# A change to a kernel

A Trainium2 kernel in Tile for eight cores. Each change is traced through the code before it is run; then its result is given, and at the end why.

## The inputs

From the reference program:

~~~python
kernel_name = 'mk_sandwich_d1_jaxref_r4_d6cbc8'
~~~

The reference program's inputs, by name, type and shape, before any split over the cores:

~~~text
L0_attn_x: bfloat16 [4, 1024, 256]
L0_attn_W_in: bfloat16 [512, 256]
L0_attn_conv_w: bfloat16 [256, 3]
L0_attn_W_x: bfloat16 [96, 256]
L0_attn_W_dt: bfloat16 [256, 64]
L0_attn_b_dt: bfloat16 [256]
L0_attn_A_log: bfloat16 [256, 16]
L0_attn_D_param: bfloat16 [256]
L0_attn_W_C: bfloat16 [256, 16]
L0_attn_W_out: bfloat16 [256, 256]
L0_ffn_gate_w: bfloat16 [8, 256]
L0_ffn_W1: bfloat16 [8, 256, 1024]
L0_ffn_b1: bfloat16 [8, 1024]
L0_ffn_W2: bfloat16 [8, 1024, 256]
L0_ffn_b2: bfloat16 [8, 256]
L0_ffn_sW1: bfloat16 [256, 1024]
L0_ffn_sb1: bfloat16 [1024]
L0_ffn_sW2: bfloat16 [1024, 256]
L0_ffn_sb2: bfloat16 [256]
~~~

## The kernel

This version passes the check below.

~~~python
from concourse import mybir
import concourse.bass as bass
from concourse.replica_groups import get_hbm_peer, logical_to_physical_core_id
from concourse.kernels.custom_comms.operand import get_peer_info
from concourse.libnrt import PhysicalAddress
F32 = mybir.dt.float32
BF = mybir.dt.bfloat16
ALU = mybir.AluOpType
AF = mybir.ActivationFunctionType
POOL = mybir.EngineType.Pool
ENG = mybir.EngineType
T, D, N, R, H, F, E = 1024, 256, 16, 64, 256, 1024, 8
L = 512
NCH = T // L
HL = L // 2
TB = HL // 128
C = 96
EPS = 1e-5
DTEPS = 1e-5
def input_shard_spec():
    return {
        "L0_attn_x": (("core_a", "core_b"), None, None),
        "L0_attn_W_dt": ("hbm", None),
        "L0_attn_b_dt": ("hbm",),
        "L0_attn_A_log": ("hbm", None),
        "L0_attn_D_param": ("hbm",),
        "L0_attn_W_C": ("hbm", None),
    }
def rank_pa(arm, r):
    base = arm.logical - arm.logical % 8
    phys = logical_to_physical_core_id(base + r, arm.node_id_4)
    return PhysicalAddress.from_phys(phys % 128, node_id=arm.node_id_4)
def kernel(tc, ins, outs):
    nc = tc.nc
    from contextlib import ExitStack
    with ExitStack() as ctx:
        _body(ctx, tc, nc, ins, outs)
def _body(ctx, tc, nc, ins, outs):
    I = lambda n: ins["L0_attn_" + n]
    G = lambda n: ins["L0_ffn_" + n]
    V, S, P_, PE = nc.vector, nc.scalar, nc.gpsimd, nc.tensor
    cst = ctx.enter_context(tc.sbuf_pool(name="cst", bufs=1))
    drm = ctx.enter_context(tc.tile_pool(name="drm", bufs=1, space=bass.MemoryType.DRAM))
    wk = ctx.enter_context(tc.sbuf_pool(name="wk", bufs=2))
    ps = ctx.enter_context(tc.psum_pool(name="ps", bufs=1))
    def psum(tag, shape, dt=F32):
        return ps.tile(shape, dt, name=tag, tag=tag, bufs={"w": 4, "bx": 2, "ss": 1, "acc": 1}[tag])
    spid = nc.sync.partition_id()
    sh = spid % 2
    x = I("x")[0]
    xt = wk.tile([128, 8, D], BF, name="xt", tag="p4", bufs=4)
    xv = x.rearrange("(j p) d -> p j d", p=128)
    nc.sync.dma_start(out=xt[:, 0:3], in_=xv[:, 0:3])
    nc.scalar.dma_start(out=xt[:, 3:5], in_=xv[:, 3:5])
    win = cst.tile([128, 4, D], BF, name="win")
    Win = I("W_in")
    cw = cst.tile([128, 2, 3], BF, name="cw")
    wxd = cst.tile([64, D], BF, name="wxd")
    wxb = cst.tile([16, D], BF, name="wxb")
    wxc = cst.tile([16, D], BF, name="wxc")
    wdt = cst.tile([128, R], BF, name="wdt")
    wc = cst.tile([128, N], BF, name="wc")
    vec = cst.tile([128, 2], BF, name="vec")
    alog = cst.tile([128, N], BF, name="alog")
    gw = cst.tile([8, H], BF, name="gw")
    nc.sync.dma_start(out=cw[:], in_=I("conv_w").rearrange("(k p) j -> p k j", p=128))
    nc.scalar.dma_start(out=win[:], in_=Win.rearrange("(k p) d -> p k d", p=128))
    wout = cst.tile([128, 2, D], BF, name="wout")
    nc.scalar.dma_start(out=wout[:], in_=I("W_out").rearrange("(k p) d -> p k d", p=128))
    nc.scalar.dma_start(out=alog[:], in_=I("A_log")[:, :])
    nc.sync.dma_start(out=wdt[:], in_=I("W_dt")[:, :])
    nc.sync.dma_start(out=wc[:], in_=I("W_C")[:, :])
    nc.sync.dma_start(out=wxd[:], in_=I("W_x")[0:64, :])
    nc.scalar.dma_start(out=wxb[:], in_=I("W_x")[64:80, :])
    nc.sync.dma_start(out=wxc[:], in_=I("W_x")[80:96, :])
    nc.sync.dma_start(out=gw[:], in_=G("gate_w")[:, :])
    with nc.allow_non_contiguous_dma(reason="per-partition vectors"):
        nc.sync.dma_start(out=vec[:, 0:1], in_=I("b_dt")[:].rearrange("(p o) -> p o", o=1))
        nc.sync.dma_start(out=vec[:, 1:2], in_=I("D_param")[:].rearrange("(p o) -> p o", o=1))
    nc.sync.dma_start(out=xt[:, 5:8], in_=xv[:, 5:8])
    xres = cst.tile([128, NCH, TB, D], BF, name="xres")
    for c in range(NCH):
        nc.sync.dma_start(
            out=xres[:, c],
            in_=x[bass.ds(sh * HL + c * L, HL), :].rearrange("(j p) d -> p j d", p=128))
    yr = cst.tile([128, NCH, HL], BF, name="yr")
    b1 = cst.tile([8, E, 128], BF, name="b1")
    nc.sync.dma_start(out=b1[:], in_=G("b1").rearrange("e (k f) -> k e f", k=8))
    sb1 = cst.tile([8, 128], BF, name="sb1")
    nc.sync.dma_start(out=sb1[:], in_=G("sb1").rearrange("(k f) -> k f", k=8))
    b2 = cst.tile([8, H], BF, name="b2")
    nc.sync.dma_start(out=b2[0:8], in_=G("b2")[:, :])
    sb2 = cst.tile([1, H], BF, name="sb2")
    nc.sync.dma_start(out=sb2[:], in_=G("sb2").rearrange("(o f) -> o f", o=1))
    sw1 = cst.tile([128, 2, F], BF, name="sw1")
    nc.sync.dma_start(out=sw1[:], in_=G("sW1").rearrange("(k p) f -> p k f", p=128))
    sw2 = cst.tile([128, 8, H], BF, name="sw2")
    nc.sync.dma_start(out=sw2[:], in_=G("sW2").rearrange("(k p) f -> p k f", p=128))
    big = drm.tile([NCH, 128, 8, TB, D], BF, name="big")
    w1 = cst.tile([128, E, 2, F], BF, name="w1")
    w2 = cst.tile([128, E, 8, H], BF, name="w2")
    def load_experts(es, after=None):
        for e in es:
            for dst, src in ((w1[:, e], G("W1")[e].rearrange("(k p) f -> p k f", p=128)),
                             (w2[:, e], G("W2")[e].rearrange("(k p) f -> p k f", p=128))):
                d = nc.sync.dma_start(out=dst, in_=src)
                if after is not None:
                    tc.add_manual_dep(d.ins, after.ins.name,
                                      mybir.DependencyInfo(mybir.DependencyClass.Sync, mybir.DependencyReason.DATA),
                                      reason="keeps the queues free for the exchange")
    load_experts(range(4))
    ident = cst.tile([128, 128], BF, name="ident")
    xnT = wk.tile([128, 2, T + 2], BF, name="xnT", tag="xnT", bufs=1)
    mhalf = cst.tile([128, 8], F32, name="mhalf")
    tri = cst.tile([128, 128], BF, name="tri")
    ones = cst.tile([128, 128], BF, name="ones")
    io = cst.tile([128, C], F32, name="io")
    iob = cst.tile([128, C], BF, name="iob")
    sl = cst.tile([128, N], BF, name="sl")
    mv = cst.tile([128, 8, 2], F32, name="mv")
    rs = cst.tile([128, 8], F32, name="rs")
    cwf = cst.tile([128, 2, 3], F32, name="cwf")
    dg = cst.tile([128, 2, 3, 128], BF, name="dg")
    wcv = wk.tile([128, 2, 2, 3, 128], BF, name="wcv", tag="Pm", bufs=1)
    wdtT = cst.tile([64, 128], BF, name="wdtT")
    wcT = cst.tile([16, 128], BF, name="wcT")
    wbg = cst.tile([128, 48], BF, name="wbg")
    wbT = wbg[:, 0:32].rearrange("p (k n) -> p k n", k=2)
    gT = wbg[:, 32:48].rearrange("p (k n) -> p k n", k=2)
    wdc = cst.tile([128, 2, 2, 128], BF, name="wdc")
    vecf = cst.tile([128, 2], F32, name="vecf")
    xs = cst.tile([128, 2, T], BF, name="xs")
    sp = cst.tile([128, T], F32, name="sp")
    sz = cst.tile([128, NCH, TB, D], BF, name="sz")
    wzT = cst.tile([128, 2, D], BF, name="wzT")
    woT = cst.tile([128, 2, D], BF, name="woT")
    gsn = cst.tile([128, 8], F32, name="gsn")
    bT = cst.tile([128, 72], F32, name="bT")
    sb1T = bT[:, 64:72]
    def ln_stats(in_ap, mv_ap):
        st = wk.tile([128, 6], F32, name="st", tag="st", bufs=8)
        V.bn_stats(out=st[:], in_=in_ap)
        V.bn_aggr(out=mv_ap, in_=st[:])
    def rstd(out_ap, var_ap, eps=EPS):
        w = out_ap.shape[1]
        ve = wk.tile([128, 8], F32, name="ve", tag="ve", bufs=4)
        P_.tensor_scalar(out=ve[:, 0:w], in0=var_ap, scalar1=eps, scalar2=None, op0=ALU.add)
        P_.tensor_tensor(out=out_ap, in0=ve[:, 0:w], in1=mhalf[:, 0:w], op=ALU.pow)
    def attn_xn(lo_, hi_):
        for j in range(lo_, hi_):
            V.tensor_scalar(out=xt[:, j], in0=xt[:, j], scalar1=mv[:, j, 0:1], scalar2=rs[:, j:j + 1],
                            op0=ALU.subtract, op1=ALU.mult)
    def attn_tr(lo_, hi_, copy=None):
        j = lo_
        while j < hi_:
            w = min(2, hi_ - j)
            pt = psum("w", [128, 2, 256])
            for hb in range(2):
                for i in range(w):
                    PE.matmul(pt[:, hb, i * 128:(i + 1) * 128], xt[:, j + i, hb * 128:(hb + 1) * 128], ident[:],
                              start=True, stop=True)
            (copy or S.copy)(xnT[:, :, 1 + j * 128:1 + (j + w) * 128], pt[:, :, 0:w * 128])
            j += w
    na = cst.tile([128, N], F32, name="na")
    nab = cst.tile([128, N], F32, name="nab")
    def xs_mm(pt, c, k, lo_=0, hi_=6):
        for i in range(lo_, hi_):
            hb, j = i // 3, i % 3
            PE.matmul(pt[:], wcv[:, hb, k, j], xnT[:, hb, c * L + j:c * L + j + L], start=i == 0, stop=i == 5)
    def tanh_(pt):
        e_ = wk.tile([128, 512], F32, name="sil", tag="f2k", bufs=4)
        S.activation(e_[:], pt[:], AF.Tanh)
        return e_
    def silu_mult(out, pt, e_):
        V.scalar_tensor_tensor(out=out, in0=e_, scalar=1.0, in1=pt, op0=ALU.add, op1=ALU.mult)
    def dt_mm(c):
        pt = psum("w", [128, 512])
        for k in range(2):
            PE.matmul(pt[:], wdc[:, k, 0], xs[:, k, c * L:(c + 1) * L], start=k == 0, stop=k == 1)
        return pt
    def tr_weight(src, dst, sc):
        pt = psum("bx", [128, 512])
        for hb in range(2):
            for k in range(2):
                PE.matmul(pt[:, hb * 256 + k * 128:hb * 256 + (k + 1) * 128], src(k, hb), ident[:], start=True, stop=True)
        return lambda: S.activation(dst[:], pt[:].rearrange("p (h e) -> p h e", h=2), AF.Copy, scale=sc)
    def z_mm(c):
        pt = psum("w", [128, 512])
        for tb in range(TB):
            for hb in range(2):
                PE.matmul(pt[:, tb * 256:(tb + 1) * 256],
                          xnT[:, hb, bass.ds(ph * HL + (1 + c * L + tb * 128), 128)],
                          wzT[:, hb], start=hb == 0, stop=hb == 1)
        return pt
    out_v = outs[0].rearrange("b (c h j p) d -> p b h c j d", c=NCH, h=2, p=128)
    out_w = outs[0].rearrange("b (c q p) d -> p b c q d", c=NCH, p=128)
    Ans = {}
    Us = {}
    def exps(c, lo_=0, hi_=N):
        for n in range(lo_, hi_):
            An = Ans[c, n] = wk.tile([128, L], F32, name="An", tag="An", bufs=16)
            S.activation(An[:], sp[:, c * L:(c + 1) * L], AF.Exp, bias=nab[:, n:n + 1], scale=na[:, n:n + 1])
    def prep_b(c):
        pt = psum("w", [128, 512])
        for q in range(L // 128):
            for k in range(2):
                PE.matmul(pt[:, q * 16:(q + 1) * 16], xs[:, k, c * L + q * 128:c * L + (q + 1) * 128], wbT[:, k],
                          start=k == 0, stop=k == 1)
        return pt
    def prep_b2(c, pt):
        bt = wk.tile([128, L // 128, N], BF, name="bt", tag="bt", bufs=2)
        V.tensor_copy(bt[:], pt[:, 0:(L // 128) * 16].rearrange("p (q n) -> p q n", n=N))
        Us[c, "bt"] = bt
    def prep_u(c):
        u = wk.tile([128, L], BF, name="u", tag="u", bufs=1)
        V.scalar_tensor_tensor(out=u[:], in0=sp[:, c * L:(c + 1) * L], scalar=DTEPS, in1=xs[:, bass.ds(vh, 1), c * L:(c + 1) * L].rearrange("p o t -> p (o t)"),
                               op0=ALU.add, op1=ALU.mult)
        pt = psum("w", [128, 512])
        for q in range(L // 128):
            PE.matmul(pt[:, q * 128:(q + 1) * 128], u[:, q * 128:(q + 1) * 128], ident[:], start=True, stop=True)
        uT = wk.tile([128, L // 128, 128], BF, name="uT", tag="uT", bufs=2)
        Us[c, "uT"] = uT
        (V.tensor_copy if c == 0 else S.copy)(uT[:], pt[:].rearrange("p (q d) -> p q d", d=128))
    def prep_c(c):
        pt = psum("w", [128, 512])
        for k in range(2):
            PE.matmul(pt[:], wdc[:, k, 1], xs[:, k, c * L:(c + 1) * L], start=k == 0, stop=k == 1)
        cb = wk.tile([128, L], BF, name="cb", tag="cb", bufs=2)
        S.copy(cb[:], pt[:])
        Us[c, "cb"] = cb
    def diag(c, n):
        if (c, "dg", n) in Us:
            return
        dgb = Us[c, "dg", n] = wk.tile([128, L // 128, 128], BF, name="dgb", tag="dgb", bufs=4)
        P_.affine_select(out=dgb[:], in_=Us[c, "bt"][:, :, n:n + 1].to_broadcast([128, L // 128, 128]),
                         compare_op=ALU.is_equal, fill=0.0, base=0,
                         pattern=[[0, L // 128], [-1, 128]], channel_multiplier=1)
    def heat(pt, k):
        for _ in range(k):
            PE.matmul(pt[:], ident[:], xnT[:, 0, 0:512], start=True, stop=True)
    def bx_mm(c, n, hot=None):
        diag(c, n)
        bx = Us[c, "bx", n] = psum("bx", [128, L])
        heat(bx, 1 if hot is None else hot)
        for q in range(L // 128):
            PE.matmul(bx[:, q * 128:(q + 1) * 128], Us[c, "uT"][:, q], Us[c, "dg", n][:, q], start=True, stop=True)
    def scan_pe(c, n, ss, hot=None):
        def acc():
            PE.matmul(ss[:], ident[:], Us.pop((c, "sn", n))[:], start=n == 0, stop=n == N - 1)
        if n == N - 1:
            acc()
        if n + 2 < N:
            bx_mm(c, n + 2, hot)
        elif c + 1 < NCH:
            bx_mm(c + 1, n + 2 - N, hot)
        if n < N - 1:
            acc()
    def scan_dve(c, n):
        sn = Us[c, "sn", n] = wk.tile([128, L], BF, name="sn", tag="sn", bufs=3)
        Us["last"] = V.tensor_tensor_scan(out=sn[:], data0=Ans[c, n][:], data1=Us[c, "bx", n][:],
                             initial=0.0 if c == 0 else sl[:, n:n + 1], op0=ALU.mult, op1=ALU.add)
        if n + 3 < N:
            diag(c, n + 3)
        elif c + 1 < NCH:
            diag(c + 1, n + 3 - N)
        if c + 1 < NCH:
            P_.tensor_copy(sl[:, n:n + 1], sn[:, L - 1:L])
    def scan_y(c, ss):
        cs = slice(c * L, (c + 1) * L)
        cb = Us[c, "cb"]
        t1 = wk.tile([128, L], F32, name="t1", tag="f2k", bufs=4)
        V.tensor_tensor(out=t1[:], in0=ss[:], in1=cb[:], op=ALU.mult)
        y = wk.tile([128, L], BF, name="y", tag="y", bufs=2)
        V.scalar_tensor_tensor(out=y[:], in0=xs[:, bass.ds(vh, 1), cs].rearrange("p o t -> p (o t)"), scalar=vecf[:, 1:2], in1=t1[:], op0=ALU.mult, op1=ALU.add)
        return y
    def route(c, y, st):
        x1 = wk.tile([128, TB, H], F32, name="x1", tag="x1", bufs=2)
        hi = wk.tile([128, TB, H], BF, name="hi", tag="hi", bufs=2)
        xh = wk.tile([128, TB, H], BF, name="xh", tag="xh", bufs=1)
        lo = wk.tile([128, TB, H], BF, name="lo", tag="lo", bufs=1)
        gt = wk.tile([128, TB, H], F32, name="gt", tag="f2k", bufs=4)
        mv1 = wk.tile([128, 2, TB, 2], F32, name="mv1", tag="mv1", bufs=2)
        rs1 = wk.tile([128, 2, TB], F32, name="rs1", tag="rs1", bufs=2)
        pt = psum("w", [128, 512])
        if c == 0:
            heat(pt, 4)
        for tb in range(TB):
            PE.matmul(pt[:, tb * 256:(tb + 1) * 256], y[:, bass.ds(ph * HL + tb * 128, 128)], woT[:, bass.ds(ph, 1)].rearrange("p o d -> p (o d)"), start=True, stop=False)
            PE.matmul(pt[:, tb * 256:(tb + 1) * 256], yr[:, c, tb * 128:(tb + 1) * 128], woT[:, bass.ds(1 - ph, 1)].rearrange("p o d -> p (o d)"), start=False, stop=True)
        yield "proj"
        V.tensor_tensor(out=gt[:], in0=pt[:].rearrange("p (j d) -> p j d", j=TB), in1=sz[:, c], op=ALU.mult)
        for tb in range(TB):
            ln_stats(gt[:, tb], mv1[:, 0, tb])
        rstd(rs1[:, 0], mv1[:, 0, :, 1])
        yield "ln1"
        for tb in range(TB):
            V.tensor_scalar(out=gt[:, tb], in0=gt[:, tb], scalar1=mv1[:, 0, tb, 0:1], scalar2=rs1[:, 0, tb:tb + 1],
                            op0=ALU.subtract, op1=ALU.mult)
        V.tensor_tensor(out=xh[:], in0=gt[:], in1=xres[:, c], op=ALU.add)
        V.tensor_tensor(out=x1[:], in0=gt[:], in1=xres[:, c], op=ALU.add)
        xT = wk.tile([128, 2, 2, HL], BF, name="xT", tag="xT", bufs=1)
        def transp(src, dst, hot=0):
            pt = psum("w", [128, 512])
            if c == 0:
                heat(pt, hot)
            for hb in range(2):
                for tb in range(TB):
                    o = hb * HL + tb * 128
                    PE.matmul(pt[:, o:o + 128], src[:, tb, hb * 128:(hb + 1) * 128], ident[:], start=True, stop=True)
            S.copy(dst, pt[:].rearrange("p (k t) -> p k t", k=2))
        transp(xh, xT[:, 0], 6)
        V.tensor_tensor(out=lo[:], in0=x1[:], in1=xh[:], op=ALU.subtract)
        yield "xh"
        transp(lo, xT[:, 1], 1)
        for tb in range(TB):
            ln_stats(x1[:, tb], mv1[:, 1, tb])
        rstd(rs1[:, 1], mv1[:, 1, :, 1])
        yield "lo"
        pl = psum("w", [128, 512])
        for tb in range(TB):
            i = 0
            for src in range(2):
                for hb in range(2):
                    PE.matmul(pl[:, tb * 8:(tb + 1) * 8], xT[:, src, hb, tb * 128:(tb + 1) * 128], gT[:, hb],
                              start=i == 0, stop=i == 3)
                    i += 1
        for tb in range(TB):
            V.tensor_scalar(out=hi[:, tb], in0=x1[:, tb], scalar1=mv1[:, 1, tb, 0:1], scalar2=rs1[:, 1, tb:tb + 1],
                            op0=ALU.subtract, op1=ALU.mult)
        hT = wk.tile([128, 2, HL], BF, name="hT", tag="hT", bufs=2)
        transp(hi, hT[:], 0)
        st["hT"] = hT
        lg = wk.tile([128, TB, E], F32, name="lg", tag="lg", bufs=2)
        for tb in range(TB):
            V.scalar_tensor_tensor(out=lg[:, tb], in0=gsn[:], scalar=mv1[:, 1, tb, 0:1], in1=pl[:, tb * 8:(tb + 1) * 8],
                                   op0=ALU.mult, op1=ALU.add)
        m8 = wk.tile([128, TB, 8], F32, name="m8", tag="m8", bufs=2)
        i8 = wk.tile([128, TB, 8], mybir.dt.uint16, name="i8", tag="i8", bufs=2)
        for tb in range(TB):
            V.max(out=m8[:, tb], in_=lg[:, tb])
            V.max_index(out=i8[:, tb], in_max=m8[:, tb], in_values=lg[:, tb])
        mk = wk.tile([128, 2, TB, E], F32, name="mk", tag="mk", bufs=2)
        mb = wk.tile([128, TB, E], BF, name="mb", tag="mb", bufs=2)
        V.tensor_tensor(out=mk[:], in0=io[:, 0:8].unsqueeze(1).unsqueeze(1).to_broadcast([128, 2, TB, E]),
                        in1=i8[:, :, 0:2].rearrange("p j k -> p k j").unsqueeze(3).to_broadcast([128, 2, TB, E]), op=ALU.is_equal)
        V.tensor_tensor(out=mb[:], in0=mk[:, 0], in1=mk[:, 1], op=ALU.add)
        yield "mb"
        pp = psum("w", [128, 512])
        if c == 0:
            heat(pp, 1)
        for tb in range(TB):
            PE.matmul(pp[:, tb * 8:(tb + 1) * 8], tri[:], mb[:, tb], start=True, stop=tb == 0)
            for q in range(tb):
                PE.matmul(pp[:, tb * 8:(tb + 1) * 8], ones[:], mb[:, q], start=False, stop=q == tb - 1)
        for tb in range(TB):
            PE.matmul(pp[:, TB * 8:TB * 8 + 8], ones[:], mb[:, tb], start=tb == 0, stop=tb == TB - 1)
        yield "pp"
        big_ = wk.tile([128, TB, E], F32, name="big_", tag="big_", bufs=2)
        V.tensor_scalar(out=big_[:], in0=mb[:], scalar1=-1024.0, scalar2=1024.0, op0=ALU.mult, op1=ALU.add)
        pos = wk.tile([128, TB, E], F32, name="pos", tag="pos", bufs=2)
        V.tensor_tensor(out=pos[:], in0=pp[:, 0:TB * 8].rearrange("p (j e) -> p j e", e=E), in1=big_[:], op=ALU.add)
        Pm = wk.tile([128, TB, E, C], BF, name="Pm", tag="Pm", bufs=1)
        posb = wk.tile([128, TB, E], BF, name="posb", tag="posb", bufs=2)
        V.tensor_copy(posb[:], pos[:])
        for hf in range(2):
            V.tensor_tensor(
                out=Pm[:, :, 4 * hf:4 * hf + 4], in0=iob[:].unsqueeze(1).unsqueeze(1).to_broadcast([128, TB, 4, C]),
                in1=posb[:, :, 4 * hf:4 * hf + 4].unsqueeze(3).to_broadcast([128, TB, 4, C]), op=ALU.is_equal)
        yield "pm"
        xg = wk.tile([128, 2, E, C], BF, name="xg", tag="xg", bufs=2)
        for hf in range(2):
            for hb in range(2):
                pt = psum("w", [128, 512])
                if c == 0 and hf == 0 and hb == 0:
                    heat(pt, 4)
                for tb in range(TB):
                    PE.matmul(pt[:, 0:4 * C], hi[:, tb, hb * 128:(hb + 1) * 128], Pm[:, tb, 4 * hf:4 * hf + 4],
                              start=tb == 0, stop=tb == TB - 1)
                (V.tensor_copy if hb and c else S.copy)(xg[:, hb, 4 * hf:4 * hf + 4], pt[:, 0:4 * C].rearrange("p (e c) -> p e c", e=4))
        df = wk.tile([128, TB], F32, name="df", tag="df", bufs=2)
        V.tensor_tensor(out=df[:], in0=m8[:, :, 0], in1=m8[:, :, 1], op=ALU.subtract)
        V.tensor_tensor(out=df[:], in0=df[:], in1=rs1[:, 1], op=ALU.mult)
        wa = wk.tile([128, TB, 2], F32, name="wa", tag="wa", bufs=2)
        th = wk.tile([128, TB], F32, name="th", tag="th", bufs=2)
        S.activation(th[:], df[:], AF.Tanh, scale=0.5)
        V.tensor_scalar(out=wa[:, :, 0], in0=th[:], scalar1=0.5, scalar2=0.5, op0=ALU.mult, op1=ALU.add)
        V.tensor_scalar(out=wa[:, :, 1], in0=th[:], scalar1=-0.5, scalar2=0.5, op0=ALU.mult, op1=ALU.add)
        wt = wk.tile([128, TB, E], F32, name="wt", tag="wt", bufs=2)
        wtb = wk.tile([128, TB, E], BF, name="wtb", tag="wtb", bufs=2)
        for tb in range(TB):
            V.tensor_scalar(out=mk[:, 0, tb], in0=mk[:, 0, tb], scalar1=wa[:, tb, 0:1], scalar2=None, op0=ALU.mult)
            V.scalar_tensor_tensor(out=wtb[:, tb], in0=mk[:, 1, tb], scalar=wa[:, tb, 1:2], in1=mk[:, 0, tb],
                                   op0=ALU.mult, op1=ALU.add)
        cmx = wk.tile([1, 1], mybir.dt.int32, name="cmx", tag="cmx", bufs=2)
        V.tensor_reduce(out=cmx[:], in_=pp[0:1, TB * 8:TB * 8 + 8], op=ALU.max, axis=mybir.AxisListType.X)
        st.update(x1=x1, xg=xg, Pm=Pm, wtb=wtb, hi=hi, posb=posb, cmx=cmx)
    def shared_units(c, st):
        u = []
        st["sg"] = sg = {}
        def w1u(f2):
            if f2 == 0:
                sg["t"] = wk.tile([128, 8, HL], BF, name="sg", tag="p4", bufs=4)
            pt = psum("w", [128, 512])
            for f in range(2):
                fb = 2 * f2 + f
                for hb in range(2):
                    PE.matmul(pt[:, f * HL:(f + 1) * HL], sw1[:, hb, fb * 128:(fb + 1) * 128], st["hT"][:, hb],
                              start=hb == 0, stop=hb == 1)
            for f in range(2):
                fb = 2 * f2 + f
                S.activation(sg["t"][:, fb], pt[:, f * HL:(f + 1) * HL], AF.Gelu, bias=sb1T[:, fb:fb + 1])
        def w2u(tb, fh):
            if tb == 0 and fh == 0:
                st["accp"] = psum("acc", [128, TB, H])
                PE.matmul(st["accp"][:], ones[0:1, :], sb2[:].unsqueeze(1).to_broadcast([1, TB, H]), start=True, stop=False)
            for fb in range(4 * fh, 4 * fh + 4):
                PE.matmul(st["accp"][:, tb], sg["t"][:, fb, tb * 128:(tb + 1) * 128], sw2[:, fb], start=False, stop=False)
        return ([(0.55, lambda f2=f2: w1u(f2)) for f2 in range(4)], [(0.55, lambda tb=tb, fh=fh: w2u(tb, fh)) for tb in range(TB) for fh in range(2)])
    def expert_units(c, st):
        hgs, yss = {}, {}
        def slotw():
            pw = psum("w", [128, 512])
            for e in range(E):
                for tb in range(TB):
                    PE.matmul(pw[0:C, e * 8:e * 8 + 8], st["Pm"][:, tb, e], st["wtb"][:, tb, 0:8], start=tb == 0, stop=tb == TB - 1)
            ws = st["ws"] = wk.tile([C, E * 8], F32, name="ws", tag="ws", bufs=2)
            S.copy(ws[:], pw[0:C, 0:E * 8])
        def b2u():
            pw = psum("w", [128, 512])
            for tb in range(TB):
                PE.matmul(pw[0:8, tb * 128:(tb + 1) * 128], st["wtb"][:, tb], ident[:], start=True, stop=True)
            wtT = wk.tile([8, HL], BF, name="wtT", tag="wtT", bufs=2)
            S.copy(wtT[:], pw[0:8, 0:HL])
            st["wtT"] = wtT
        def b2m():
            for tb in range(TB):
                PE.matmul(st["accp"][:, tb], st["wtT"][:, tb * 128:(tb + 1) * 128], b2[:], start=False, stop=False)
        def smu(e2):
            if e2 == 0:
                st["Sm"] = wk.tile([C, E, HL], BF, name="Sm", tag="p4", bufs=4)
            pt = psum("w", [128, 512])
            for e in range(2):
                for tb in range(TB):
                    o = e * HL + tb * 128
                    PE.matmul(pt[0:C, o:o + 128], st["Pm"][:, tb, 2 * e2 + e], ident[:], start=True, stop=True)
            (S.copy if c == 0 else V.tensor_copy)(st["Sm"][:, 2 * e2:2 * e2 + 2], pt[0:C, :].rearrange("p (e t) -> p e t", e=2))
        def A(e, f4):
            if f4 == 0:
                hgs[e] = wk.tile([128, 8, C], BF, name="hg", tag="hg", bufs=2)
            hg = hgs[e]
            pt = psum("w", [128, 512])
            pb = c == 0 and f4 == 1 and e in (2, 4, 6, 7)
            if pb:
                PE.matmul(pt[:, 0:4 * C], b1[:, e], ident[0:8, 4 * f4:4 * f4 + 4].unsqueeze(2).to_broadcast([8, 4, C]),
                          start=True, stop=False)
            for f in range(4):
                fb = 4 * f4 + f
                for hb in range(2):
                    PE.matmul(pt[:, f * C:(f + 1) * C], w1[:, e, hb, fb * 128:(fb + 1) * 128], st["xg"][:, hb, e],
                              start=hb == 0 and not pb, stop=hb == 1 and (f == 3 or not pb))
            if pb:
                S.activation(hg[:, 4 * f4:4 * f4 + 4], pt[:, 0:4 * C].rearrange("p (f c) -> p f c", f=4), AF.Gelu)
                return
            if c == 0:
                for f in range(4):
                    q = e * 8 + 4 * f4 + f
                    S.activation(hg[:, 4 * f4 + f], pt[:, f * C:(f + 1) * C], AF.Gelu, bias=bT[:, q:q + 1])
                return
            hp = wk.tile([128, 4, C], F32, name="hp", tag="f2k", bufs=4)
            V.tensor_tensor(out=hp[:], in0=pt[:, 0:4 * C].rearrange("p (f c) -> p f c", f=4), op=ALU.add,
                            in1=bT[:, e * 8 + 4 * f4:e * 8 + 4 * f4 + 4].unsqueeze(2).to_broadcast([128, 4, C]))
            S.activation(hg[:, 4 * f4:4 * f4 + 4], hp[:], AF.Gelu)
        pys = {}
        def B0(e):
            py = pys[e] = psum("w", [128, 512])
            for fb in range(4):
                PE.matmul(py[0:C, 0:H], hgs[e][:, fb], w2[:, e, fb], start=fb == 0, stop=False)
        def B(e):
            py = pys[e]
            for fb in range(4, 8):
                PE.matmul(py[0:C, 0:H], hgs[e][:, fb], w2[:, e, fb], start=False, stop=fb == 7)
            ys = yss[e] = wk.tile([C, H], BF, name="ys", tag="ys", bufs=2)
            S.activation(ys[:], py[0:C, 0:H], AF.Copy, scale=st["ws"][:, e * 9:e * 9 + 1])
        def Dm(e):
            for tb in range(TB):
                PE.matmul(st["accp"][:, tb], st["Sm"][:, e, tb * 128:(tb + 1) * 128], yss[e][:], start=False,
                          stop=e == E - 1 and tb == TB - 1)
        u = {}
        for e in range(E):
            u["A%d0" % e] = (0.45, lambda e=e: A(e, 0))
            u["A%d1" % e] = (0.45, lambda e=e: A(e, 1))
            u["b%d" % e] = (0.55, lambda e=e: B0(e))
            u["B%d" % e] = (0.55, lambda e=e: B(e))
            u["D%d" % e] = (0.3, lambda e=e: Dm(e))
        for e2 in range(4):
            u["S%d" % e2] = (0.3, lambda e2=e2: smu(e2))
        u["W"] = (0.5, slotw)
        u["T"] = (0.2, b2u)
        u["b"] = (0.2, b2m)
        u["O"] = (0.5, lambda: overflow(c, st))
        return u
    class Fill:
        def __init__(self):
            self.q = []
        def __call__(self, us):
            while self.q and us > 0.2:
                cost, fn = self.q.pop(0)
                fn()
                us -= cost
    def overflow(c, st):
        cnt = nc.values_load(st["cmx"][0:1, 0:1], min_val=0, max_val=HL)
        with tc.If(cnt > C, preferred_fallthrough_block=False):
            with tc.For_i(0, E) as e:
                for r in range(1, -(-HL // C)):
                    posr = wk.tile([128, TB], BF, name="posr", tag="posr", bufs=1)
                    V.tensor_scalar(out=posr[:].unsqueeze(2), in0=st["posb"][:, :, bass.ds(e, 1)], scalar1=float(-r * C), scalar2=None,
                                    op0=ALU.add)
                    Pr = wk.tile([128, TB, C], BF, name="Pr", tag="lo", bufs=1)
                    V.tensor_tensor(out=Pr[:], in0=iob[:].unsqueeze(1).to_broadcast([128, TB, C]),
                                    in1=posr[:].unsqueeze(2).to_broadcast([128, TB, C]), op=ALU.is_equal)
                    pt = psum("w", [128, 512])
                    for hb in range(2):
                        for tb in range(TB):
                            PE.matmul(pt[:, hb * C:(hb + 1) * C], st["hi"][:, tb, hb * 128:(hb + 1) * 128], Pr[:, tb],
                                      start=tb == 0, stop=tb == TB - 1)
                    xr = wk.tile([128, 2, C], BF, name="xr", tag="xr", bufs=1)
                    V.tensor_copy(xr[:], pt[:, 0:2 * C].rearrange("p (k c) -> p k c", k=2))
                    pt = psum("w", [128, 512])
                    for tb in range(TB):
                        PE.matmul(pt[0:C, tb * 128:(tb + 1) * 128], Pr[:, tb], ident[:], start=True, stop=True)
                    for tb in range(TB):
                        PE.matmul(pt[0:C, HL:HL + 8], Pr[:, tb], st["wtb"][:, tb], start=tb == 0, stop=tb == TB - 1)
                    Sr = wk.tile([C, HL], BF, name="Sr", tag="xh", bufs=1)
                    wr = wk.tile([C, 8], F32, name="wr", tag="wr", bufs=1)
                    V.tensor_copy(Sr[:], pt[0:C, 0:HL])
                    V.tensor_copy(wr[:], pt[0:C, HL:HL + 8])
                    wr1 = wk.tile([C, 1], F32, name="wr1", tag="wr1", bufs=1)
                    V.tensor_copy(wr1[:], wr[:, bass.ds(e, 1)])
                    hg = wk.tile([128, 8, C], BF, name="hgo", tag="hgo", bufs=1)
                    for f4 in range(2):
                        pt = psum("w", [128, 512])
                        for f in range(4):
                            fb = 4 * f4 + f
                            for hb in range(2):
                                PE.matmul(pt[:, f * C:(f + 1) * C],
                                          w1[:, bass.ds(e, 1), hb, fb * 128:(fb + 1) * 128].rearrange("p o f -> p (o f)"),
                                          xr[:, hb], start=hb == 0, stop=hb == 1)
                        hp = wk.tile([128, 4, C], F32, name="hp", tag="f2k", bufs=4)
                        V.tensor_tensor(out=hp[:], in0=pt[:, 0:4 * C].rearrange("p (f c) -> p f c", f=4), op=ALU.add,
                                        in1=bT[:, bass.ds(e * 8 + 4 * f4, 4)].unsqueeze(2).to_broadcast([128, 4, C]))
                        S.activation(hg[:, 4 * f4:4 * f4 + 4], hp[:], AF.Gelu)
                    py = psum("w", [128, 512])
                    for fb in range(8):
                        PE.matmul(py[0:C, 0:H], hg[:, fb], w2[:, bass.ds(e, 1), fb].rearrange("p o f -> p (o f)"),
                                  start=fb == 0, stop=fb == 7)
                    ys = wk.tile([C, H], BF, name="yso", tag="u", bufs=1)
                    S.activation(ys[:], py[0:C, 0:H], AF.Copy, scale=wr1[:])
                    for tb in range(TB):
                        PE.matmul(st["accp"][:, tb], Sr[:, tb * 128:(tb + 1) * 128], ys[:], start=False, stop=False)
    def final(c, st):
        x1, acc = st["x1"], [st["accp"][:, tb] for tb in range(TB)]
        mv2 = wk.tile([128, TB, 2], F32, name="mv2", tag="mv2", bufs=2)
        rs2 = wk.tile([128, TB], F32, name="rs2", tag="rs2", bufs=2)
        ob = wk.tile([128, TB, H], BF, name="ob", tag="ob", bufs=2)
        of = wk.tile([128, TB, H], F32, name="of", tag="f2k", bufs=4)
        st["ob"] = ob
        for tb in range(TB):
            ln_stats(acc[tb], mv2[:, tb])
        rstd(rs2[:], mv2[:, :, 1])
        yield
        for tb in range(TB):
            V.tensor_scalar(out=of[:, tb], in0=acc[tb], scalar1=mv2[:, tb, 0:1], scalar2=rs2[:, tb:tb + 1],
                            op0=ALU.subtract, op1=ALU.mult)
            V.tensor_tensor(out=ob[:, tb], in0=of[:, tb], in1=x1[:, tb], op=ALU.add)
    def exchange(cc, send_y, send_o):
        for arm in tc.SwitchCoreId([POOL], n=128):
            r = arm.logical % 8
            h = r & 1
            if send_y is not None:
                c, y = send_y
                p = get_hbm_peer(arm.pa)
                cc.remote_dma(yr[:, c], y[:, (1 - h) * HL:(2 - h) * HL], remote_sem=cc.sems[c], pid=p.peer_pid,
                              routing_id=p.peer_routing_id, dma_engine_mask=p.peer_dma_mask)
            if send_o is not None:
                c, ob = send_o
                sem = cc.sems[NCH + c]
                if r != 0:
                    p = get_peer_info(arm.pa, rank_pa(arm, 0))
                    cc.remote_dma(big[c, :, r], ob[:], remote_sem=sem, pid=p.peer_pid,
                                  routing_id=p.peer_routing_id, dma_engine_mask=p.peer_dma_mask)
                else:
                    tot = sum(bin(get_peer_info(rank_pa(arm, q), arm.pa).peer_dma_mask).count("1") for q in range(1, 8))
                    cc.wait_inc(sem, tot, acquire=[big[c, :, 1:]])
        if send_y is not None:
            cc.wait_inc(cc.sems[send_y[0]], 16, acquire=[yr[:, send_y[0]]])
    def final_last(c, st):
        x1, acc = st["x1"], [st["accp"][:, tb] for tb in range(TB)]
        mv2 = wk.tile([128, TB, 2], F32, name="mv2", tag="mv2", bufs=2)
        rs2 = wk.tile([128, TB], F32, name="rs2", tag="rs2", bufs=2)
        nb = wk.tile([128, 1], F32, name="nb", tag="nb", bufs=1)
        ob = st["ob"] = wk.tile([128, TB, H], BF, name="ob", tag="ob", bufs=2)
        of = wk.tile([128, TB, H], F32, name="of", tag="f2k", bufs=4)
        ln_stats(acc[0], mv2[:, 0])
        rstd(rs2[:, 0:1], mv2[:, 0:1, 1])
        ln_stats(acc[1], mv2[:, 1])
        rstd(rs2[:, 1:2], mv2[:, 1:2, 1])
        V.tensor_scalar(out=of[:, 0], in0=acc[0], scalar1=mv2[:, 0, 0:1], scalar2=rs2[:, 0:1], op0=ALU.subtract, op1=ALU.mult)
        V.tensor_tensor(out=ob[:, 0], in0=of[:, 0], in1=x1[:, 0], op=ALU.add)
        V.scalar_tensor_tensor(out=nb[:], in0=mv2[:, 1, 0:1], scalar=-1.0, in1=rs2[:, 1:2], op0=ALU.mult, op1=ALU.mult)
        S.activation(of[:, 1], acc[1], AF.Identity, bias=nb[:], scale=rs2[:, 1:2])
        yield
        V.tensor_tensor(out=ob[:, 1], in0=of[:, 1], in1=x1[:, 1], op=ALU.add)
    def send_block(cc, c, ob, tb):
        for arm in tc.SwitchCoreId([POOL], n=128):
            r = arm.logical % 8
            sem = cc.sems[NCH + c + tb]
            if r != 0:
                p = get_peer_info(arm.pa, rank_pa(arm, 0))
                cc.remote_dma(big[c, :, r, tb], ob[:, tb], remote_sem=sem, pid=p.peer_pid,
                              routing_id=p.peer_routing_id, dma_engine_mask=p.peer_dma_mask)
            else:
                tot = sum(bin(get_peer_info(rank_pa(arm, q), arm.pa).peer_dma_mask).count("1") for q in range(1, 8))
                cc.wait_inc(sem, tot, acquire=[big[c, :, 1:, tb]])
    def store_block(c, ob, tb):
        o = outs[0].rearrange("b (c h j p) d -> c j p b h d", c=NCH, h=2, p=128)[c, tb]
        v = big[c, :, :, tb].rearrange("p (b h) d -> p b h d", h=2)
        with tc.If(spid == 0):
            nc.sync.dma_start(out=o[:, 0, 0], in_=ob[:, tb])
            nc.sync.dma_start(out=o[:, :, 1], in_=v[:, :, 1])
            nc.sync.dma_start(out=o[:, 1:4, 0], in_=v[:, 1:4, 0])
    def store(c, ob):
        o = outs[0].rearrange("b (c q p) d -> c p b q d", c=NCH, p=128)[c]
        with tc.If(spid == 0):
            nc.sync.dma_start(out=o[:, 0, 0:TB], in_=ob[:])
            nc.sync.dma_start(out=o[:, 0, TB:], in_=big[c, :, 1])
            for b in range(1, 4):
                nc.sync.dma_start(out=o[:, b], in_=big[c, :, 2 * b:2 * b + 2].rearrange("p h j d -> p (h j) d"))
    with tc.manual_schedule(engines={ENG.PE, ENG.Activation, ENG.DVE, ENG.Pool}):
        warm = wk.tile([128, 512], BF, name="warm", tag="y", bufs=2)
        V.memset(warm[:], 0.5)
        vh = nc.vector.partition_id() % 2
        ph = nc.tensor.partition_id() % 2
        wps = psum("acc", [128, 512])
        def warmup(k):
            for i in range(k):
                PE.matmul(wps[:], warm[:, 0:128], warm[:], start=True, stop=True)
        warmup(12)
        P_.memset(ident[:], 1.0)
        P_.affine_select(out=ident[:], in_=ident[:], compare_op=ALU.is_equal, fill=0.0, base=0,
                         pattern=[[-1, 128]], channel_multiplier=1)
        P_.memset(xnT[:, :, 0:1], 0.0)
        P_.memset(xnT[:, :, T + 1:T + 2], 0.0)
        P_.memset(mhalf[:], -0.5)
        P_.memset(ones[:], 1.0)
        P_.memset(tri[:], 1.0)
        P_.affine_select(out=tri[:], in_=tri[:], compare_op=ALU.is_gt, fill=0.0, base=0,
                         pattern=[[1, 128]], channel_multiplier=-1)
        P_.iota(io[:], [[1, C]], base=0, channel_multiplier=0, allow_small_or_imprecise_dtypes=True)
        P_.tensor_copy(iob[:], io[:])
        S.preload_act_table_set("exp_and_others")
        S.activation(na[:], alog[:], AF.Exp)
        S.preload_act_table_set("silu_and_others")
        for j in range(3):
            ln_stats(xt[:, j], mv[:, j])
        rstd(rs[:, 0:3], mv[:, 0:3, 1])
        for j in range(3, 5):
            ln_stats(xt[:, j], mv[:, j])
        rstd(rs[:, 3:5], mv[:, 3:5, 1])
        V.tensor_copy(cwf[:], cw[:])
        def wconv(k):
            for j in range(3):
                V.tensor_scalar(out=dg[:, k, j], in0=ident[:], scalar1=cwf[:, k, j:j + 1], scalar2=0.5, op0=ALU.mult, op1=ALU.mult)
        def wconv_mm(k):
            for hb in range(2):
                pt = psum("w", [128, 512])
                PE.matmul(pt[:, 0:384], win[:, k, hb * 128:(hb + 1) * 128], dg[:, k], start=True, stop=True)
                S.copy(wcv[:, hb, k], pt[:, 0:384].rearrange("p (j e) -> p j e", j=3))
        wconv(0)
        attn_xn(0, 5)
        wconv(1)
        for j in range(5, 8):
            ln_stats(xt[:, j], mv[:, j])
        rstd(rs[:, 5:8], mv[:, 5:8, 1])
        ev_z = tr_weight(lambda k, hb: win[:, 2 + k, hb * 128:(hb + 1) * 128], wzT, 0.5)
        ev_o = tr_weight(lambda k, hb: wout[:, k, hb * 128:(hb + 1) * 128], woT, 1.0)
        wconv_mm(0)
        warmup(1)
        attn_tr(0, 5)
        wconv_mm(1)
        warmup(2)
        ptw = psum("w", [128, 512])
        PE.matmul(ptw[0:64, 0:128], wdt[:], ident[:], start=True, stop=True)
        PE.matmul(ptw[0:16, 128:256], wc[:], ident[:], start=True, stop=True)
        PE.matmul(ptw[:, 256:272], wxb[:, 0:128], ident[0:16, 0:16], start=True, stop=True)
        PE.matmul(ptw[:, 272:288], wxb[:, 128:256], ident[0:16, 0:16], start=True, stop=True)
        PE.matmul(ptw[:, 288:296], gw[:, 0:128], ident[0:8, 0:8], start=True, stop=True)
        PE.matmul(ptw[:, 296:304], gw[:, 128:256], ident[0:8, 0:8], start=True, stop=True)
        S.copy(wdtT[:], ptw[0:64, 0:128])
        S.copy(wcT[:], ptw[0:16, 128:256])
        S.copy(wbg[:], ptw[:, 256:304])
        pts = [psum("w", [128, 512]) for _ in range(2)]
        xs_mm(pts[0], 0, 0)
        ev_z()
        S.activation(xs[:, 0, 0:L], pts[0][:], AF.Silu, scale=2.0)
        ev_o()
        ptw = psum("w", [128, 512])
        for k in range(2):
            PE.matmul(ptw[:, k * 256:k * 256 + 128], wxd[:, k * 128:(k + 1) * 128], wdtT[:], start=True, stop=True)
            PE.matmul(ptw[:, k * 256 + 128:k * 256 + 256], wxc[:, k * 128:(k + 1) * 128], wcT[:], start=True, stop=True)
        xs_mm(pts[1], 0, 1)
        V.tensor_copy(wdc[:], ptw[:].rearrange("p (k j d) -> p k j d", k=2, j=2))
        V.tensor_copy(vecf[:], vec[:])
        V.tensor_scalar(out=na[:], in0=na[:], scalar1=-1.0, scalar2=None, op0=ALU.mult)
        V.tensor_scalar(out=nab[:], in0=na[:], scalar1=DTEPS, scalar2=None, op0=ALU.mult)
        attn_xn(5, 8)
        attn_tr(5, 8, V.tensor_copy)
        S.activation(xs[:, 1, 0:L], pts[1][:], AF.Silu, scale=2.0)
        S.preload_act_table_set("softplus")
        pt = dt_mm(0)
        S.activation(sp[:, 0:L], pt[:], AF.Softplus, bias=vecf[:, 0:1])
        S.preload_act_table_set("exp_and_others")
        prep_b2(0, prep_b(0))
        for n in range(3):
            diag(0, n)
        prep_u(0)
        exps(0, 0, 5)
        bx_mm(0, 0)
        bx_mm(0, 1)
        xs1 = [psum("w", [128, 512]) for _ in range(2)]
        ss = psum("ss", [128, L])
        for n in range(N):
            scan_dve(0, n)
            scan_pe(0, n, ss, 0 if n < 7 else 1)
            if n < 6:
                xs_mm(xs1[n // 3], 1, n // 3, 2 * (n % 3), 2 * (n % 3) + 2)
            if n == 1:
                exps(0, 5, 7)
            if n == 2:
                e0 = tanh_(xs1[0])
                exps(0, 7, 9)
                pt = psum("w", [128, 512])
                PE.matmul(pt[:, 64:72], sb1[:], ident[0:8, 0:8], start=True, stop=True)
                for e in range(E):
                    PE.matmul(pt[:, e * 8:(e + 1) * 8], b1[:, e], ident[0:8, 0:8], start=True, stop=True)
                for hb in range(2):
                    PE.matmul(pt[:, 72:80], ones[:], gT[:, hb], start=hb == 0, stop=hb == 1)
                S.copy(bT[:], pt[:, 0:72])
                S.activation(gsn[:], pt[:, 72:80], AF.Copy, scale=-1.0)
            if n == 5:
                silu_mult(xs[:, 0, L:2 * L], xs1[0][:], e0[:])
                e1 = tanh_(xs1[1])
                exps(0, 9, 10)
                ptz0 = z_mm(0)
                ez0 = tanh_(ptz0)
                exps(0, 10, 16)
            if n == 7:
                silu_mult(xs[:, 1, L:2 * L], xs1[1][:], e1[:])
                ptd = dt_mm(1)
                S.preload_act_table_set("softplus")
                S.activation(sp[:, L:2 * L], ptd[:], AF.Softplus, bias=vecf[:, 0:1])
                S.preload_act_table_set("exp_and_others")
                ptb = prep_b(1)
            if n == 8:
                silu_mult(sz[:, 0], ptz0[:].rearrange("p (j d) -> p j d", j=TB), ez0[:].rearrange("p (j d) -> p j d", j=TB))
            if n == 9:
                prep_b2(1, ptb)
                prep_c(0)
            if n == 11:
                cc = ctx.enter_context(
                    tc.collective(replica_groups=[list(range(8))], shared_outs=[yr[:], big[:]], sems=2 * NCH + 1))
            if n == 13:
                prep_u(1)
                exps(1, 0, 6)
        y0 = scan_y(0, ss)
        diag(1, 3)
        exchange(cc, (0, y0), None)
        f0, f1 = {}, {}
        ss1 = psum("ss", [128, L])
        fill = Fill()
        pend = []
        nx = [0]
        def flush(hot=None):
            while pend:
                scan_pe(1, pend.pop(0), ss1, hot)
        def scans(k):
            for _ in range(k):
                if nx[0] < N:
                    scan_dve(1, nx[0])
                    pend.append(nx[0])
                    nx[0] += 1
        scans(1)
        load_experts(range(4, E), after=Us["last"])
        scans(1)
        exps(1, 6, 16)
        nsc = {"proj": 0, "ln1": 1, "xh": 0, "lo": 1, "mb": 0, "pp": 0, "pm": 2}
        u0, u1 = expert_units(0, f0), expert_units(1, f1)
        sa0, sb0 = shared_units(0, f0)
        sa1, sb1_ = shared_units(1, f1)
        def pick(u, o):
            return [u[k] for k in o.split()]
        for lab in route(0, y0, f0):
            flush()
            scans(nsc[lab])
            if lab == "lo":
                ptz1 = z_mm(1)
                ez1 = tanh_(ptz1)
            if lab == "xh":
                S.preload_act_table_set("gelu_and_others")
            if lab == "pp":
                for _, fn in sa0[0:3]:
                    fn()
            if lab == "pm":
                silu_mult(sz[:, 1], ptz1[:].rearrange("p (j d) -> p j d", j=TB), ez1[:].rearrange("p (j d) -> p j d", j=TB))
        rest = "S0 b0 B0 A20 A21 S1 S2 S3 b1 B1 D0"
        for e in range(3, E):
            rest += " A%d0 A%d1 b%d B%d D%d" % (e, e, e - 1, e - 1, e - 2)
        fill.q = pick(u0, "A00 A01") + sa0[3:] + pick(u0, "A10 A11 W T") + sb0 + pick(u0, "b " + rest + " b7 B7") + sa1[0:1] + pick(u0, "D6") + sa1[1:2] + pick(u0, "D7")
        fill(0.9)
        flush(0)
        while nx[0] < N:
            scans(1)
            fill(0.5)
            flush(0)
            if nx[0] == 10:
                prep_c(1)
        y1 = scan_y(1, ss1)
        exchange(cc, (1, y1), None)
        fill(2.0)
        overflow(0, f0)
        fl = {"proj": 0, "ln1": 4.3, "xh": 1.0, "lo": 2.4, "mb": 1.1, "pp": 0, "pm": 1.8}
        for lab in route(1, y1, f1):
            fill(fl[lab])
        fill(100)
        fin = final(0, f0)
        next(fin)
        for _, fn in pick(u1, "A00 A01"):
            fn()
        next(fin, None)
        fill.q = sa1[2:4] + pick(u1, "W T A10 A11") + sb1_ + pick(u1, "b O " + rest + " b7 B7 D6 D7")
        exchange(cc, None, (0, f0["ob"]))
        fill(100)
        fin = final_last(1, f1)
        next(fin)
        send_block(cc, 1, f1["ob"], 0)
        for _ in fin:
            pass
    store(0, f0["ob"])
    store_block(1, f1["ob"], 0)
    send_block(cc, 1, f1["ob"], 1)
    store_block(1, f1["ob"], 1)
~~~

## The check

Each version is built for the chip and then run in the instruction-level simulator with its race detector on. The run must end, and the outputs must be finite and agree with the reference within bounds. A version can fail by a data race, a semaphore race, a deadlock, NaN or inf, wrong values, a read of memory that it has not written, or a refusal by the build. The simulator fills memory that was never written with NaN and refuses most reads of bytes that still belong to an earlier tile. Tile gives a tile its slot at its first write; tiles of one tag take their slots in the order in which the code first writes them, while other ready work may be reordered; a deadlock over slots is found when the kernel is built.

## Change 1, to the kernel above

~~~diff
--- before.py
+++ after.py
@@ -449,7 +449,7 @@
                 hgs[e] = wk.tile([128, 8, C], BF, name="hg", tag="hg", bufs=2)
             hg = hgs[e]
             pt = psum("w", [128, 512])
-            pb = c == 0 and f4 == 1 and e in (2, 4, 6, 7)
+            pb = f4 == 1 and (e < 2 if c else e >= 2)
             if pb:
                 PE.matmul(pt[:, 0:4 * C], b1[:, e], ident[0:8, 4 * f4:4 * f4 + 4].unsqueeze(2).to_broadcast([8, 4, C]),
                           start=True, stop=False)
@@ -461,7 +461,7 @@
             if pb:
                 S.activation(hg[:, 4 * f4:4 * f4 + 4], pt[:, 0:4 * C].rearrange("p (f c) -> p f c", f=4), AF.Gelu)
                 return
-            if c == 0:
+            if c == 0 or e < 2:
                 for f in range(4):
                     q = e * 8 + 4 * f4 + f
                     S.activation(hg[:, 4 * f4 + f], pt[:, f * C:(f + 1) * C], AF.Gelu, bias=bT[:, q:q + 1])
@@ -807,26 +807,28 @@
             if lab == "xh":
                 S.preload_act_table_set("gelu_and_others")
             if lab == "pp":
-                for _, fn in sa0[0:3]:
+                prep_c(1)
+                for _, fn in sa0[0:2]:
                     fn()
             if lab == "pm":
                 silu_mult(sz[:, 1], ptz1[:].rearrange("p (j d) -> p j d", j=TB), ez1[:].rearrange("p (j d) -> p j d", j=TB))
         rest = "S0 b0 B0 A20 A21 S1 S2 S3 b1 B1 D0"
         for e in range(3, E):
             rest += " A%d0 A%d1 b%d B%d D%d" % (e, e, e - 1, e - 1, e - 2)
-        fill.q = pick(u0, "A00 A01") + sa0[3:] + pick(u0, "A10 A11 W T") + sb0 + pick(u0, "b " + rest + " b7 B7") + sa1[0:1] + pick(u0, "D6") + sa1[1:2] + pick(u0, "D7")
+        q0 = sa0[2:4] + pick(u0, "A00 A01 A10 A11 W T S0 S1 b0 B0 A20 A21 S2 S3 b1 B1") + sb0[0:1] + pick(u0, "A30")
+        q0 += sb0[1:2] + pick(u0, "A31") + sb0[2:4] + pick(u0, "b O D0 b2 B2 D1")
+        for e in range(4, E):
+            q0 += pick(u0, "A%d0 A%d1 b%d B%d D%d" % (e, e, e - 1, e - 1, e - 2))
+        fill.q = q0 + pick(u0, "b7 B7") + sa1[0:1] + pick(u0, "D6") + sa1[1:2] + pick(u0, "D7")
         fill(0.9)
         flush(0)
         while nx[0] < N:
             scans(1)
             fill(0.5)
             flush(0)
-            if nx[0] == 10:
-                prep_c(1)
         y1 = scan_y(1, ss1)
         exchange(cc, (1, y1), None)
         fill(2.0)
-        overflow(0, f0)
         fl = {"proj": 0, "ln1": 4.3, "xh": 1.0, "lo": 2.4, "mb": 1.1, "pp": 0, "pm": 1.8}
         for lab in route(1, y1, f1):
             fill(fl[lab])
@@ -836,7 +838,7 @@
         for _, fn in pick(u1, "A00 A01"):
             fn()
         next(fin, None)
-        fill.q = sa1[2:4] + pick(u1, "W T A10 A11") + sb1_ + pick(u1, "b O " + rest + " b7 B7 D6 D7")
+        fill.q = sa1[2:3] + pick(u1, "A10 A11") + sa1[3:4] + pick(u1, "W T") + sb1_ + pick(u1, "b O " + rest + " b7 B7 D6 D7")
         exchange(cc, None, (0, f0["ob"]))
         fill(100)
         fin = final_last(1, f1)
~~~

### Trace

1. The hunks in order.
 - `pb` in `A`: new set of (c, e, f4) that put the b1 bias through the PE. Touches `b1`, `ident`, a "w" bank and `hg`.
 - `if c == 0 or e < 2`: chunk 1, experts 0 and 1, leave the `hp` path (tag "f2k") and take per-f activations with `bT`.
 - Label "pp" of `route(0)`: `prep_c(1)` comes here ("w", tag "cb"), and only `sa0[0:2]` runs here.
 - `q0`: new order of chunk 0's units, now with "O".
 - Removed: `prep_c(1)` at `nx[0] == 10`, and the direct `overflow(0, f0)`.
 - Chunk 1's queue: `sa1[3]` moves behind A10 and A11.

2. The bias paths in `A`. For c=0: e=0,1 use `bT` for both halves; e=2..7 use `bT` at f4=0 and `pb` at f4=1. For c=1: e=0,1 use `bT` at f4=0 and `pb` at f4=1; e=2..7 use `hp`. Each (e, f4) gets its bias exactly once.
 The `pb` matmul has lhsT `b1[:, e]` [8,128] and moving `ident[0:8, 4:8]` broadcast to 8x4x96, which is 384 fp32 columns, 1536 bytes in one 2 KiB bank. Row k of `b1` is the k-th run of 128 features, so column group f gets row 4+f, as `fb = 4*f4+f` requires. It starts with `start=True` over all 384 columns; the weight matmuls then have `start=hb == 0 and not pb` = False and add. The Trainium skill's PSUM page says that such a matmul adds where the bit is set, and the first matmul set those columns. Stop falls at f=3, hb=1.

3. Who wrote the operands? `bT` is written by `S.copy(bT[:], ...)` at n=2 of the first scan; `b1` comes by DMA and is read there as well. Both are `cst` tiles that nothing rewrites. At c=1 their reads are therefore defined. The activation reads a PSUM slice and a [128,1] fp32 bias, a form the `c == 0` branch already holds. Closed.

4. `prep_c(1)` at "pp". It reads `xs[:, k, 512:1024]`, written by the `silu_mult` calls at n=5 and n=7 of the first scan, and `wdc`, set before it. "cb" has two slots: cb0 and cb1 are the only tiles. `scan_y(1)` reads `Us[1, "cb"]` later.
 "w" has four banks. Held at that point are `ptz1` (until the `silu_mult` at "pm") and `pp` (until `cmx`). The other two rotate among prep_c's tile and the two w1u tiles, each released by S work queued directly after its matmuls. Could S wait for something later? `S.copy(cb...)` waits only for its own matmuls. After "pm" `ptz1` goes free too. No cycle.

5. `sa0`. Units 0 and 1 run at "pp" with `st["hT"]` set before "mb"; unit 0 creates `sg`. Units 2 and 3 lead `q0`. `w2u(tb, 0)` reads fb 0..3 (units 0, 1), and `w2u(tb, 1)` reads fb 4..7 (units 2, 3), all written before `sb0[0]`. Tag "p4" is first written in the order xt, sg0, Sm0, sg1, Sm1; the fifth takes a slot of something finished.

6. Where does each unit of `q0` run? Before the scan loop `nx` is 1+1+1+1+2 = 6, so there are 10 trips.
 - `fill(0.9)`: sa0[2], sa0[3].
 - Trips of 0.5: A00; A01; A10; A11; W; T and S0; S1 (0.5-0.3 leaves 0.2, not above 0.2); b0; B0; A20.
 - `fill(2.0)`: A21, S2, S3, b1, B1, ending at -0.15.
 - `route(1)`, "proj": nothing. "ln1" with 4.3: sb0[0] 3.75, A30 3.30, sb0[1] 2.75, A31 2.30, sb0[2] 1.75, sb0[3] 1.20, b 1.00, O 0.50, D0 about 0.2; b2 may follow by rounding.
 So O now runs in the middle of `route(1)`, after "ln1".

7. Does O there meet a live tile in a tag it shares? It uses "lo" (`Pr`) and "xh" (`Sr`), each with one slot. `xh` of chunk 1 is first written after the "ln1" yield, and `lo` after that. Chunk 0's `xh` and `lo` were last read in `route(0)`. Had O come one label later, after "xh", `lo` would be live and `Pr` would block on it; the count of 4.3 leaves O three tenths above the 0.2 threshold, so rounding cannot move it.
 Tag "u" (`yso`, one slot): the last `u` is from `prep_u(1)`, read long before.

8. "f2k" has four slots and `gt` of chunk 1 is live across O: written before "ln1", read after. `hp` in the loop writes two tiles per r, r = 1 and 2, four per body. Each is read at once by its Gelu and ends there. Three slots remain, since t1 of `scan_y(1)` and `ez1` are done and Tile allocates from the free pool. No wait on `gt` is needed.
 "w": chunk 1's projection tile was consumed by the multiply into `gt`; no `py` is open, because B1 came before and b2 after. The four banks are free once queued readers finish.

9. What does O read? `cmx`, `posb`, `hi`, `wtb` of chunk 0 have two slots each, and chunk 1's versions are later. It does not read `Pm`. It adds to `accp`, which sb0[0] opened with `start=True` over all 512 columns; all its matmuls have `start=False, stop=False`, and D7 at tb=1 has the stop. The removed direct call is replaced once: "O" occurs once in `q0`. `exchange(cc, (1, y1), None)` precedes the If both before and after the change, so no wait crosses it anew.

10. `Pm` has one slot, and chunk 1 writes it between "pp" and "pm". Its chunk 0 readers W, S0..S3 have all been issued by `fill(2.0)`. Closed by the count in step 6.

11. `hg` and `ys`, two slots each. A20 follows B0, A30 follows B1, A40 follows B2, and likewise to A70 after B5. B2 writes the third `ys` after D0 has read the first; B3 follows D1; B7 follows D5. D0 to D7 each occur once: D0, D1, then D2..D5 in the loop for e=4..7, then D6, D7. Each D needs `Sm`, complete after S3.

12. `py` across labels: only one is open at a time. While `pp` of chunk 1 is also held, two "w" banks still rotate, and the next fill begins with the B that frees `py`. `route(1)` does not wait for it.

13. `sa1[0]` needs `f1["hT"]`. From b2 on the queue costs 1.4 + 4*2.3 + 1.1 = 11.7 before it; "xh", "lo", "mb" and "pm" give only 6.3 plus small overshoots. It falls in `fill(100)`, after the route is finished.
 Chunk 1: `sa1[2]`, A10, A11, `sa1[3]`, W, T, then `sb1_`, whose first unit opens the single "acc" bank after `final(0)` has been driven to its end by `next(fin, None)`. `hg` of experts 0 and 1 fit two slots after chunk 0's B6 and B7. The unchanged `rest` still defines the string used here.

14. Weighing. The riskiest new access is O's use of the one-slot tags "lo" and "xh" within `route(1)`; it closes because O falls in the "ln1" fill, before `V.tensor_tensor(out=xh[:], ...)`. Live `gt` in "f2k" is the second, closed by three other slots. The bias paths are complete and `accp` is opened before every add. No fault remains, so the forecast is that the version passes.

Verdict before the run: it passes the check (chance of passing: 83 in 100).

### Result

The version deadlocked.

~~~text
concourse.bass_interp.DeadlockException: Deadlock detected!
Tile hp_1616 (needed by I-1571, BassTileConditionalBlock from kernel.py::512) is waiting for a slot of tag 'f2k' of pool 'wk' (bufs=4); only 1 of that tag's slots is held (by gt_1494), but this control-flow block can't start until as many are free as its body uses.
If the tiles on a line above must be live at the same time, raise bufs= for their tag or give some of them another tag.
Core 0, ins I-1704, InstMatmult from kernel.py::486 deadlocked waiting for instruction I-1702, InstMatmult from kernel.py::559 to start in instruction I-1704
Core 0, ins I-1704, InstMatmult from kernel.py::486 deadlocked waiting for instruction I-1703, InstMatmult from kernel.py::559 to start in instruction I-1704
Core 0, ins I-1704, InstMatmult from kernel.py::486 deadlocked waiting for instruction I-1571, BassTileConditionalBlock from kernel.py::512 to start in instruction I-1704
Core 0, ins I-1705, InstMatmult from kernel.py::486 deadlocked waiting for instruction I-1704, InstMatmult from kernel.py::486 to start in instruction I-1705
Core 0, ins I-1706, InstTensorScalarPtr from kernel.py::297 deadlocked waiting for instruction I-1571, BassTileConditionalBlock from kernel.py::512 to start in instruction I-1706
Core 0, ins I-1707, InstTensorScalarPtr from kernel.py::297 deadlocked waiting for instruction I-1706, InstTensorScalarPtr from kernel.py::297 to start in instruction I-1707
Core 0, ins I-1708, InstTensorTensor from kernel.py::299 deadlocked waiting for instruction I-1706, InstTensorScalarPtr from kernel.py::297 to complete in instruction I-1708
Core 0, ins I-1708, InstTensorTensor from kernel.py::299 deadlocked waiting for instruction I-1707, InstTensorScalarPtr from kernel.py::297 to complete in instruction I-1708
Core 0, ins I-1708, InstTensorTensor from kernels/tile_own_da4679af77
~~~

## Trying a fix

Step 8 of the trace has the place but draws the wrong conclusion: `gt_1494` is live across O in "f2k", and the three remaining slots are not enough. `hp_1616` belongs to the If, I-1571, whose body writes four `hp` tiles (r = 1, 2; two f4 each), so the block needs all four slots.

~~~diff
--- before.py
+++ after.py
@@ -546,5 +546,5 @@
                                           w1[:, bass.ds(e, 1), hb, fb * 128:(fb + 1) * 128].rearrange("p o f -> p (o f)"),
                                           xr[:, hb], start=hb == 0, stop=hb == 1)
-                        hp = wk.tile([128, 4, C], F32, name="hp", tag="f2k", bufs=4)
+                        hp = wk.tile([128, 4, C], F32, name="hp", tag="xT", bufs=1)
                         V.tensor_tensor(out=hp[:], in0=pt[:, 0:4 * C].rearrange("p (f c) -> p f c", f=4), op=ALU.add,
                                         in1=bT[:, bass.ds(e * 8 + 4 * f4, 4)].unsqueeze(2).to_broadcast([128, 4, C]))
~~~

The body no longer takes "f2k", so `gt` may stay live. Tag "xT" is free in the "ln1" fill: chunk 0's `xT` was last read for `pl`, and chunk 1's is written after O. In chunk 1, O follows the route. Its slot has 2048 bytes, `hp` needs 1536, so no space is added, and the four tiles take turns behind their Gelus. The body's demand for all four "w" banks looks met. A hidden later fault is the main risk. Chance of passing: 86 in 100.

The patched version passed the check.

The pass confirms that taking the block's `hp` out of "f2k" ends the deadlock. It does not show whether the input took the overflow branch, and the patched version was not run on a chip. The patch cures the fault for the check, adds no SBUF and keeps all of change 1. It gives up the alternation of `hp` slots inside the block, which now also needs "xT" free at its start. Another place to mend may be the queue, with `sb0` and O before `route(1)`; that was not run.

## Why change 1 failed

The message gives the rule that decides: a control-flow block cannot start until as many slots of a tag are free as its body uses. The readers of `gt` that would free the missing slot are queued behind the block, which closes the cycle; the D0 matmuls merely wait behind it. In the passing kernel `overflow(0, f0)` stood before the loop over `route(1)`, so chunk 1's `gt` did not exist yet.

On a chip. The build stops while the instructions are being ordered, so no program exists and nothing reaches a chip.

The trace in hindsight. Step 8 found the pair and had both counts, then closed with "No wait on `gt` is needed". It assumed that tiles inside the If take slots one after another as each Gelu ends, while the scheduler starts the If as one unit.

Step 7 asked the right question for "lo" and "xh", and its close holds, but its margin is misstated: O starts with 1.00 left, eight tenths above the 0.2 threshold, and three tenths is what stays above it after O is spent. Step 14 repeats the false close, so its pass does not follow. In step 6, b2 by rounding did not occur: I-1706, the first normalising instruction of the route, follows directly on D0's two matmuls. Without it, step 12 is wrong that the next fill begins with the B that frees `py`: from "xh" to "pm" each b is followed by its B within the same fill, so no `py` is open across a label of `route(1)`. Its close, that no `py` blocks the route, stands. Steps 6 and 13 otherwise place the units rightly, and the patched version kept that order and passed.

To carry over. When a conditional block is moved, count per tag every slot that the tiles first written in its body use, and compare it with the slots free at the block's start. A tile that is live there and released only by work queued behind the block closes a cycle when the block needs its slot.
